# A change to a kernel

A Trainium2 kernel in raw Bass. Each change is traced through the code before it is run; then its result is given, and at the end why.

## The inputs

From the reference program:

~~~python
kernel_name = 'mk_macaron_d2_jaxref_r8_e40b61'
~~~

The reference program's inputs, by name, type and shape:

~~~text
L0_attn_x: float32 [4, 1024, 128]
L0_attn_wq: float32 [128, 16, 64]
L0_attn_bq: float32 [16, 64]
L0_attn_wk: float32 [128, 16, 64]
L0_attn_bk: float32 [16, 64]
L0_attn_wv: float32 [128, 16, 64]
L0_attn_bv: float32 [16, 64]
L0_attn_wo: float32 [16, 64, 128]
L0_attn_bo: float32 [128]
L0_ffn_Wq: float32 [128, 128]
L0_ffn_Wk_c: float32 [128, 32]
L0_ffn_Wv_c: float32 [128, 32]
L0_ffn_Wk: float32 [32, 128]
L0_ffn_Wv: float32 [32, 128]
L0_ffn_Wo: float32 [128, 128]
L0_ffn_W_shared_in: float32 [128, 512]
L0_ffn_W_shared_out: float32 [256, 128]
L0_ffn_W1_shared: float32 [128, 512]
L0_ffn_W2_experts: float32 [8, 256, 128]
L0_ffn_Wg_gate: float32 [128, 2]
L0_ffn_We_gate: float32 [128, 8]
L0_ffn_group_bias: float32 [2]
L0_ffn_expert_bias: float32 [8]
L0_ffn_norm1_w: float32 [128]
L0_ffn_norm2_w: float32 [128]
L1_attn_W_qkv: float32 [128, 3072]
L1_attn_b_qkv: float32 [3072]
L1_attn_W_out: float32 [1024, 128]
L1_attn_b_out: float32 [128]
L1_ffn_gate_w: float32 [14, 128]
L1_ffn_w1: float32 [14, 128, 256]
L1_ffn_b1: float32 [14, 256]
L1_ffn_w2: float32 [14, 256, 128]
L1_ffn_b2: float32 [14, 128]
~~~

## The kernel

This version passes the check below. Parts that the changes do not touch are left out, as marked.

~~~python
from contextlib import ExitStack
from itertools import count
import numpy as np
import concourse.bass as bass
from concourse import mybir
F32 = mybir.dt.float32
BF16 = mybir.dt.bfloat16
ALU = mybir.AluOpType
ACT = mybir.ActivationFunctionType
AX = mybir.AxisListType
P = 128
BATCH, SEQ, D = 4, 1024, 128
TOKENS = BATCH * SEQ
BT = 512
# ... lines 15 to 19 left out
GH = 4
NG = H0 // GH
# ... lines 22 to 25 left out
VW = 32
KT = SEQ // P
HID, E0, EPG = 256, 8, 4
GA = 2
H1, HD = 16, 64
NP = H1 // 2
# ... lines 32 to 34 left out
class Chain:
    def __init__(self, engine, sem, start=0):
        self.engine, self.sem, self.start, self.n = engine, sem, start, 0
    def tick(self, ins):
        ins.then_inc(self.sem, 1)
# ... lines 40 to 47 left out
def build(nc, a, out, upto=99):
    with ExitStack() as ctx:
        X = ctx.enter_context(nc.sbuf_tensor("X", [P, NT + TPB, D], F32))
# ... lines 51 to 53 left out
        PS = ctx.enter_context(nc.psum_tensor("PS", [P, 8, BT], F32))
# ... lines 55 to 75 left out
STAGES = count()
def stage(nc, ctx):
    number = next(STAGES)
# ... lines 79 to 81 left out
    def sem(name):
        if not sems:
            ctx.callback(clear)
        sems.append(nc.alloc_semaphore(f"{name}_{number}"))
# ... lines 86 to 90 left out
def start(nc, a, g):
    X, IDN, PW = g["X"], g["IDN"], g["PW"]
# ... lines 93 to 105 left out
def finish(nc, g, out):
    X = g["X"]
# ... lines 108 to 115 left out
def layernorm(nc, g):
    X, XN, XNT, IDN, PS, PW = (g[k] for k in ("X", "XN", "XNT", "IDN", "PS", "PW"))
    with ExitStack() as ctx:
# ... lines 119 to 128 left out
        with nc.Block() as block:
# ... lines 130 to 150 left out
            def _(pool):
                with pool.Fori(0, NBLK // 2) as it:
                    for u in range(2):
                        n = 2 * it + u
                        pool.wait_ge(s_mv, TPB * n + TPB)
                        pool.tensor_tensor(ve[:, u, :], mv[:, u, :, 1], eps[:, :], ALU.add).then_inc(s_ve, 1)
# ... lines 157 to 179 left out
def rope_project(nc, a, g):
    XNT, IDN, PS = g["XNT"], g["IDN"], g["PS"]
    DC = a["L0_ffn_Wk_c"].shape[1]
    with ExitStack() as ctx:
# ... lines 184 to 193 left out
        qk = sb("rp_qk", [P, 2, BT])
# ... lines 195 to 200 left out
        with nc.Block() as block:
# ... lines 202 to 248 left out
            def _(dve):
# ... lines 250 to 259 left out
                with dve.Fori(0, BATCH) as b:
                    for u in range(2):
# ... lines 262 to 269 left out
                        dve.tensor_tensor(qk[:, :, :], t1[:, :, :], t2[:, :, :], ALU.add).then_inc(s_qk, 1)
# ... lines 271 to 277 left out
            def _(act):
                with act.Fori(0, BATCH) as b:
                    for u in range(2):
# ... lines 281 to 289 left out
                        act.activation(parts[:, u, 0, :, :], qk[:, :, :], ACT.Copy).then_inc(s_h, 1)
                        act.wait_ge(s_qk, 2 * n + 2)
                        act.activation(parts[:, u, 1, :, :], res[:, :, :], ACT.Copy).then_inc(s_h, 1)
def rope_attention(nc, a, g):
    IDN, PS, QK, V, O = (g[k] for k in ("IDN", "PS", "QK", "V", "O"))
    ITERS = BATCH * NG
    STEPS = HALVES * KT
    PH = GH // 2
    TILES = PH * KT * HALVES
    LOADS = PH * (PARTS + 1)
    LATE = 3
    REST = [(1, c) for c in range(TILES // 2, TILES)]
    FIRST = [(0, c) for c in range(TILES)]
    BEGIN = [(1, c) for c in range(TILES // 2)]
    PRO = FIRST + BEGIN[:LATE] + [("turn", 0)] + BEGIN[LATE:]
    RING = REST + FIRST[:LATE] + [("turn", 1)] + FIRST[LATE:] + BEGIN[:LATE] + [("turn", 0)] + BEGIN[LATE:]
    assert len(RING) % 3 == 0
    with ExitStack() as ctx:
        sb, sem = stage(nc, ctx)
        Q = sb("ra_q", [P, 2, GH, SEQ], BF16)
        K = sb("ra_k", [P, 2, GH, SEQ], BF16)
# ... lines 311 to 320 left out
        s_mr = [[sem(f"ra_max_rows{p}_{u}") for u in range(2)] for p in range(2)]
# ... lines 322 to 333 left out
        with nc.Block() as block:
            @block.sync
            def _(sp):
# ... lines 337 to 347 left out
                def max_rows(ready, pair, u):
                    sp.wait_ge(s_mp, ready)
                    for i in range(PARTS):
                        sp.dma_start(Q[KMAX + i:KMAX + i + 1, u, PH * pair:PH * (pair + 1), :].rearrange(
                            "o j (t p) -> o (j t) p", p=P), mp[:, pair, u, i, :]).then_inc(s_mr[pair][u], 16)
# ... lines 353 to 369 left out
                sp.wait_ge(s_mr[0][0], 16 * PARTS * (ITERS // 2 + 1))
            @block.gpsimd
            def _(pool):
                def store(n, h, pairs=(0, 1)):
                    pool.wait_ge(s_of, 2 * n + h + 1)
                    for pair in pairs:
                        rows, half = slice(VW * PH * pair, VW * PH * (pair + 1)), (pair + h + 1) % 2
                        pool.dma_start(O[n + (1 if pair < h else 0), rows, half * BT:(half + 1) * BT],
                                       ot[rows, h, :]).then_inc(s_os[h], 16)
# ... lines 379 to 383 left out
                pool.wait_ge(s_os[0], 32 * (ITERS + 1))
                pool.wait_ge(s_os[1], 32 * ITERS + 16)
            @block.tensor
            def _(pe):
                def ring(number, place, use, n2, u):
                    if not isinstance(number, int) or number >= 3:
                        pe.wait_ge(s_max, number - 2)
                    if use[0] == "turn":
                        pe.wait_ge(s_mx, n2)
                        pe.transpose(PS[0:PH * KT, 5 + place % 3, 0:P], m[:, use[1], :], IDN[:, :]).then_inc(s_tile, 1)
                    else:
                        pair, c = use
                        j, t, h = PH * pair + c // (KT * HALVES), c // HALVES % KT, c % HALVES
                        pe.matmul(PS[:, 5 + place % 3, :], Q[0:KMAX, u, j, t * P:(t + 1) * P],
                                  K[0:KMAX, u, j, h * BT:(h + 1) * BT], start=True, stop=True).then_inc(s_tile, 1)
# ... lines 399 to 421 left out
                with pe.Fori(0, ITERS // 2) as it:
                    for u in range(2):
                        n = 2 * it + u
                        done = 0
                        for s in range(STEPS):
                            for pair in range(2):
                                if s == KT * pair:
                                    pe.wait_ge(s_mr[pair][u], 16 * PARTS * (it + 1))
                                scores(n, s, pair, u)
                                upto = len(RING) * (2 * s + pair + 1) // (2 * STEPS)
                                while done < upto:
                                    use = RING[done]
                                    if use in (FIRST[0], BEGIN[0]):
                                        pe.wait_ge(s_qk[use[0]][1 - u], 16 * LOADS * (it + 1 + u))
                                    ring(len(PRO) + len(RING) * n + done, len(PRO) + done, use,
# ... lines 437 to 443 left out
                for s in range(KT):
                    scores(ITERS, s, 1, 0)
                    if s == 1:
                        pe.wait_ge(s_of, 2 * ITERS + 1)
                    weigh((s - 1) % STEPS, 0 if s else 1, (1,) if s else (0, 1))
                pe.wait_ge(s_exp[1], STEPS * ITERS + KT)
                weigh(KT - 1, 0, (1,))
            @block.scalar
            def _(act):
# ... lines 453 to 462 left out
                def output(n, h, rows=slice(0, P)):
                    act.wait_ge(s_pv, STEPS * n + KT * h + 2)
                    act.wait_ge(s_os[h], 32 * n)
                    act.activation(ot[rows, h, :], PS[rows, 4, :], ACT.Copy).then_inc(s_of, 1)
                act.wait_ge(s_set, SETS)
                values(0, 16)
                with act.Fori(0, ITERS // 2) as it:
                    for u in range(2):
                        n = 2 * it + u
                        for s in range(STEPS):
# ... lines 473 to 476 left out
                            if s == KT + 4:
                                values(1 - u, 16 * (it + 1 + u))
                for s in range(KT):
                    exps(ITERS, s, 1)
                    if s == 0:
                        output(ITERS, 0)
                output(ITERS, 1, slice(VW * PH, P))
            @block.vector
            def _(dve):
                dve.memset(Q[64:128, :, :, :], 0.0).then_inc(s_set, 1)
                dve.memset(K[64:96, :, :, :], 0.0).then_inc(s_set, 1)
                dve.memset(K[96:128, :, :, :], 1.0).then_inc(s_set, 1)
                dve.memset(Q[0:64, 1, PH:GH, :], 0.0).then_inc(s_set, 1)
                dve.memset(K[0:64, 1, PH:GH, :], 0.0).then_inc(s_set, 1)
# ... lines 491 to 495 left out
                def read(number, place, use, passes, u, rows):
                    bank = 5 + place % 3
                    dve.wait_ge(s_tile, number + 1)
                    if use[0] == "turn":
                        pair = use[1]
                        dve.tensor_scalar(nm[:, :], PS[0:PH * KT, bank, 0:P], -1.0, None, ALU.mult).then_inc(s_max, 1)
                        dve.wait_ge(s_max, number + 1)
                        dve.wait_ge(s_mr[pair][u], rows)
                        ch = Chain(dve, s_ch, 3 * passes)
                        ch.link(dve.tensor_copy(mp[:, pair, u, 0, :], nm[:, :]))
                        ch.link(dve.tensor_tensor(nr[:, :], nm[:, :], mp[:, pair, u, 0, :], ALU.subtract))
                        ch.link(dve.tensor_copy(mp[:, pair, u, 1, :], nr[:, :]))
                        dve.tensor_tensor(mp[:, pair, u, 2, :], nr[:, :], mp[:, pair, u, 1, :],
                                          ALU.subtract).then_inc(s_mp, 1)
                    else:
                        pair, c = use
                        dve.tensor_reduce(mh[:, pair, c // HALVES, c % HALVES:c % HALVES + 1], PS[:, bank, :],
                                          AX.X, ALU.max).then_inc(s_max, 1)
                        if c == TILES - 1:
                            dve.wait_ge(s_max, number + 1)
                            dve.tensor_reduce(m[:, pair, :], mh[:, pair, :, :], AX.X, ALU.max).then_inc(s_mx, 1)
                for i, use in enumerate(PRO):
                    read(i, i, use, 0, 0, 0)
                with dve.Fori(0, ITERS // 2) as it:
                    for u in range(2):
                        n = 2 * it + u
                        for i, use in enumerate(RING):
                            second = use == ("turn", 1)
                            read(len(PRO) + len(RING) * n + i, len(PRO) + i, use, 2 * n + (1 if second else 2),
                                 u if second else 1 - u, 16 * PARTS * (it if second else it + u))
def broadcast_rows(ap, parts, n):
    return bass.AP(ap.tensor, ap.offset, [[0, parts], [1, n]])
def top2(dve, ch, p, w, lower, t1, t2, rank, n, e):
# ... lines 529 to 533 left out
    ch.link(dve.tensor_tensor(t2, t2, bc(lower, [[0, n], [e, e], [1, e]]), ALU.mult))
    ch.link(dve.tensor_tensor(t1, t1, t2, ALU.add))
    ch.link(dve.tensor_reduce(rank, t1, AX.X, ALU.add))
# ... lines 537 to 545 left out
def attention_output(nc, a, g, LG):
    XN, XNT, IDN, PS, PW, O = (g[k] for k in ("XN", "XNT", "IDN", "PS", "PW", "O"))
    G = GA + E0
    with ExitStack() as ctx:
# ... lines 550 to 570 left out
        with nc.Block() as block:
# ... lines 572 to 615 left out
            def _(dve):
                dve.wait_ge(s_w, 96)
                heads = PS[:, 0:TPB, :].rearrange("p j (h c) -> p (j h) c", c=VW)
                with dve.Fori(0, BATCH) as b:
                    for u in range(2):
# ... lines 621 to 627 left out
                        dve.tensor_tensor(y[:, :, :], PS[:, 5, :].rearrange("p (j c) -> p j c", j=TPB),
                                          XN[:, bass.ds(TPB * n, TPB), :], ALU.add).then_inc(s_y, 1)
                        dve.wait_ge(s_ss, TPB * (n + 1))
                        dve.tensor_scalar(ms[:, :], ss[:, :], 1.0 / D, RMS_EPS, ALU.mult, ALU.add).then_inc(s_ms, 1)
# ... lines 632 to 636 left out
                        dve.tensor_tensor(LG[:, bass.ds(TPB * n, TPB), :],
                                          PS[:, 7, 0:TPB * G].rearrange("p (j c) -> p j c", j=TPB),
                                          bc(gb[:, :], [[0, TPB], [1, G]]), ALU.add).then_inc(s_lg, 1)
# ... lines 640 to 658 left out
def route0(nc, a, LG, W):
    with ExitStack() as ctx:
# ... lines 661 to 676 left out
        with nc.Block() as block:
# ... lines 678 to 687 left out
            def _(dve):
# ... lines 689 to 697 left out
                ch.tick(dve.tensor_reduce(gs[:, :], ge[:, :, :], AX.X, ALU.add))
                ch.tick(dve.tensor_reduce(es[:, :], ee[:, :, :], AX.X, ALU.add))
                ch.link(dve.tensor_tensor(mg[:, :, 1], ge[:, :, 1], ge[:, :, 0], ALU.is_gt))
                ch.tick(dve.tensor_scalar(mg[:, :, 0], mg[:, :, 1], -1.0, 1.0, ALU.mult, ALU.add))
# ... lines 702 to 709 left out
def experts0(nc, a, g, W):
    X, XN, XNT, PS, PW = (g[k] for k in ("X", "XN", "XNT", "PS", "PW"))
# ... lines 712 to 714 left out
    with ExitStack() as ctx:
# ... lines 716 to 729 left out
        s_w, s_up, s_sg, s_h, s_dn, s_sh, s_ac, s_y, s_ss, s_ms, s_r, s_z, s_n2 = (
            sem("e0_" + n) for n in ("weights", "up_done", "silu_done", "hidden", "down_done", "shared_done", "combined",
                                     "y_ready", "squares", "mean", "rms", "z_ready", "norm_halved"))
        with nc.Block() as block:
# ... lines 734 to 785 left out
            def _(dve):
# ... lines 787 to 789 left out
                with dve.Fori(0, NBLK) as n:
# ... lines 791 to 795 left out
                    for j in range(TPB):
                        for x in range(E0):
# ... lines 798 to 801 left out
                            dve.scalar_tensor_tensor(
                                acc[:, j, :], PS[:, x // EB, x % EB * D:(x % EB + 1) * D], W[:, TPB * n + j, x:x + 1],
                                acc[:, j, :] if x else XN[:, TPB * n + j, :], ALU.mult, ALU.add).then_inc(s_ac, 1)
                    dve.wait_ge(s_ac, E0 * TPB * (n + 1))
                    dve.wait_ge(s_sh, n + 1)
                    dve.tensor_tensor(y[:, :, :], PS[:, 2, :].rearrange("p (j c) -> p j c", j=TPB), acc[:, :, :],
                                      ALU.add).then_inc(s_y, 1)
                    dve.wait_ge(s_ss, TPB * (n + 1))
                    dve.tensor_scalar(ms[:, :], ss[:, :], 1.0 / D, RMS_EPS, ALU.mult, ALU.add).then_inc(s_ms, 1)
                    dve.wait_ge(s_r, n + 1)
                    for j in range(TPB):
                        dve.scalar_tensor_tensor(z[:, j, :], y[:, j, :], r[:, j:j + 1], n2[:, :],
                                                 ALU.mult, ALU.mult).then_inc(s_z, 1)
                    dve.wait_ge(s_z, TPB * (n + 1))
                    dve.tensor_tensor(X[:, bass.ds(TPB * n, TPB), :], X[:, bass.ds(TPB * n, TPB), :], z[:, :, :],
                                      ALU.add)
def linear_attention(nc, a, g):
    X, XNT, IDN, PS = (g[k] for k in ("X", "XNT", "IDN", "PS"))
    C = H1 * HD
    CB = C // BT
    PB = BT // P
    with ExitStack() as ctx:
# ... lines 824 to 831 left out
        rows = sb("la_rows", [P, NP // PB, VW])
# ... lines 833 to 848 left out
        (s_w, s_one, s_x, s_pj, s_rd, s_ex, s_re, s_km, s_kv, s_ks, s_kst, s_ksm, s_gm, s_g, s_q, s_eq, s_qm, s_dn, s_de,
         s_z, s_zb, s_zq, s_o, s_oT, s_t, s_add) = (sem("la_" + n) for n in (
             "weights", "ones", "x_ready", "projected", "psum_read", "exp_k", "relu_k", "k_ready", "kv_done", "kv_masked",
             "sums_turned", "sums_masked", "g_done", "g_copied", "q_done", "exp_relu_q", "q_ready", "denominators",
             "eps_added", "z_ready", "z_spread", "q_scaled", "output", "output_copied", "output_turned", "added"))
        with nc.Block() as block:
            @block.sync
            def _(sp):
# ... lines 857 to 866 left out
                sp.dma_start(rows[:, :, :], a["c_rows"]).then_inc(s_w, 16)
# ... lines 868 to 870 left out
            def _(pe):
                pe.wait_ge(s_w, 11 * 16)
                pe.wait_ge(s_one, 1)
                with pe.Fori(0, BATCH) as b:
                    pe.wait_ge(s_x, b + 1)
                    def project(t):
                        pe.wait_ge(s_rd, 2 * (KT * b + t))
                        for k, w in enumerate((wk, wv)):
# ... lines 879 to 907 left out
                    for c in range(HALVES):
# ... lines 909 to 919 left out
                        pe.wait_ge(s_z, n + 1)
# ... lines 921 to 935 left out
            def _(act):
                act.wait_ge(s_w, 11 * 16)
                with act.Fori(0, BATCH) as b:
# ... lines 939 to 949 left out
                    for c in range(HALVES):
                        n = HALVES * b + c
                        for p in range(NP):
# ... lines 953 to 955 left out
                            act.activation(eq[:, p % 2, :], PS[:, p % 2, :], ACT.Exp, bias=bq[:, p:p + 1]).then_inc(s_eq, 1)
                            act.activation(rq[:, p % 2, :], PS[:, p % 2, :], ACT.Relu, bias=bq[:, p:p + 1]).then_inc(s_eq, 1)
                        act.wait_ge(s_o, n + 1)
                        act.activation(oT[:, :], PS[:, 7, :], ACT.Identity, bias=bo[:, 0:1]).then_inc(s_oT, 1)
            @block.vector
            def _(dve):
                dve.memset(ones[:, :], 1.0).then_inc(s_one, 1)
                dve.wait_ge(s_w, 11 * 16)
                with dve.Fori(0, BATCH) as b:
                    for t in range(KT + 1):
                        i = KT * b + t
                        if t < KT:
                            dve.wait_ge(s_pj, 2 * i + 1)
                            dve.tensor_tensor(tk[:, t % 2, :].rearrange("p (k c) -> p k c", k=CB), PS[:, 0:CB, :],
                                              bkv[:, 0, :].rearrange("p (k c) -> p k c", k=CB), ALU.add).then_inc(s_rd, 1)
                            dve.wait_ge(s_pj, 2 * i + 2)
                            dve.wait_ge(s_kv, i - 1) if t >= 2 else dve.wait_ge(s_kv, KT * b)
                            dve.tensor_tensor(vt[:, t % 2, :].rearrange("p (k c) -> p k c", k=CB), PS[:, CB:2 * CB, :],
                                              bkv[:, 1, :].rearrange("p (k c) -> p k c", k=CB), ALU.add).then_inc(s_rd, 1)
                        if t:
                            dve.wait_ge(s_rd, 2 * i)
                            dve.wait_ge(s_re, i)
                            dve.scalar_tensor_tensor(km[:, (t - 1) % 2, :], ek[:, (t - 1) % 2, :], 1.0,
                                                     km[:, (t - 1) % 2, :], ALU.min, ALU.add).then_inc(s_km, 1)
# ... lines 980 to 984 left out
                    dve.tensor_tensor(ksm[:, :, :].rearrange("p (k q) c -> p k q c", q=PB),
                                      PS[:, 0, 0:NP * VW].rearrange("p (k q c) -> p k q c", q=PB, c=VW),
                                      bc(rows[:, :, :], [[VW, NP // PB], [0, PB], [1, VW]]), ALU.mult).then_inc(s_ksm, 1)
                    for c in range(HALVES):
                        n = HALVES * b + c
                        for p in range(NP):
# ... lines 991 to 993 left out
                            dve.scalar_tensor_tensor(qm[:, p, :], eq[:, p % 2, :], 1.0, rq[:, p % 2, :],
                                                     ALU.min, ALU.add).then_inc(s_qm, 1)
                        dve.wait_ge(s_dn, n + 1)
                        dve.tensor_scalar(de[:, :], PS[:, 4, :], LIN_EPS, None, ALU.add).then_inc(s_de, 1)
                        dve.wait_ge(s_de, n + 1)
                        dve.reciprocal(z[:, :], de[:, :]).then_inc(s_z, 1)
# ... lines 1000 to 1003 left out
                        dve.tensor_tensor(X[:, bass.ds(TPB * n, TPB), :], X[:, bass.ds(TPB * n, TPB), :],
                                          PS[:, 3, :].rearrange("p (j c) -> p j c", j=TPB), ALU.add).then_inc(s_add, 1)
# ... lines 1006 to 1013 left out
def gates1(nc, a, g, LG):
    XNT, IDN, PS = (g[k] for k in ("XNT", "IDN", "PS"))
    with ExitStack() as ctx:
# ... lines 1017 to 1020 left out
        s_w, s_t, s_g, s_x, s_l, s_r = (sem("g1_" + n) for n in ("weights", "turned", "gates", "x_ready", "logits", "read"))
        with nc.Block() as block:
# ... lines 1023 to 1027 left out
            def _(pe):
# ... lines 1029 to 1031 left out
                with pe.Fori(0, NBLK // 2) as it:
                    for u in range(2):
                        n = 2 * it + u
# ... lines 1035 to 1041 left out
            def _(act):
                act.wait_ge(s_t, 1)
                act.activation(gT[:, :], PS[:, 7, 0:E1], ACT.Copy).then_inc(s_g, 1)
                with act.Fori(0, NBLK // 2) as it:
                    for u in range(2):
                        n = 2 * it + u
# ... lines 1048 to 1050 left out
            def _(dve):
                dve.drain().then_inc(s_r, 1)
                with dve.Fori(0, NBLK // 2) as it:
                    for u in range(2):
                        n = 2 * it + u
# ... lines 1056 to 1058 left out
def route1(nc, a, LG, W):
    with ExitStack() as ctx:
# ... lines 1061 to 1070 left out
        with nc.Block() as block:
# ... lines 1072 to 1080 left out
            def _(dve):
# ... lines 1082 to 1086 left out
                ch.link(dve.tensor_reduce(gs[:, :], p[:, :, :], AX.X, ALU.add))
# ... lines 1088 to 1091 left out
                ch.link(dve.tensor_reduce(gs[:, :], W[:, :, :], AX.X, ALU.add))
# ... lines 1093 to 1095 left out
def experts1(nc, a, g, W):
    X, XN, XNT, PS = (g[k] for k in ("X", "XN", "XNT", "PS"))
    FT = F1 // P
    with ExitStack() as ctx:
# ... lines 1100 to 1109 left out
        with nc.Block() as block:
# ... lines 1111 to 1149 left out
            def _(act):
                act.wait_ge(s_w, 80)
                with act.Fori(0, NBLK) as n:
                    for e in range(E1):
                        i = E1 * n + e
                        act.wait_ge(s_dn, i - 1 if e >= 2 else E1 * n)
                        for f in range(FT):
                            act.wait_ge(s_up, FT * i + f + 1)
                            act.activation(hh[:, e % 2, f, :], PS[:, FT * (e % 2) + f, :], ACT.Gelu,
                                           bias=b1[:, e, f:f + 1]).then_inc(s_h, 1)
            @block.vector
            def _(dve):
                dve.wait_ge(s_w, 80)
                with dve.Fori(0, NBLK) as n:
                    for e in range(E1):
                        for k in range(2):
                            if k:
                                dve.wait_ge(s_dn, E1 * n + e + 1)
                            for j in range(TPB):
                                if e or k:
                                    dve.wait_ge(s_ac, adds * n + TPB * (2 * e + k - 1) + j + 1)
                                dve.scalar_tensor_tensor(
                                    acc[:, j, :], PS[:, 4 + e % 2, j * P:(j + 1) * P] if k else b2[:, e, :],
                                    W[:, TPB * n + j, e:e + 1], acc[:, j, :] if e or k else XN[:, TPB * n + j, :],
                                    ALU.mult, ALU.add).then_inc(s_ac, 1)
# ... lines 1175 to 1178 left out
                    dve.scalar_tensor_tensor(xb, acc[:, :, :], 0.5, xb, ALU.mult, ALU.add).then_inc(s_x, 1)
# ... lines 1180 to 1186 left out
def causal_attention(nc, a, g, YT):
    XNT, IDN, PS = (g[k] for k in ("XNT", "IDN", "PS"))
    ITERS = BATCH * NP
    C = H1 * HD
    STEPS = [(qc, kt) for qc in range(HALVES) for kt in range(TPB * (qc + 1))]
    NS = len(STEPS)
    TILES = [(h, t, c) for h in range(2) for t in range(KT) for c in range(t // TPB + 1)]
    VTILES = [range(0, 3), range(3, 6), range(6, KT)]
    PREP = ([("q", 0), ("q", 1), ("k", 0), ("k", 1)] + [("v", i) for i in range(len(VTILES))]
            + [("t", i) for i in range(len(TILES))] + [("m", 0)])
    OUT = {2: ("z", 1), 4: ("y", 1), TPB + 2: ("z", 0), TPB + 4: ("y", 0)}
    CHUNKS = 4
    ADDS = [sum(kt > 0 for _, kt in STEPS[:s]) for s in range(NS + 1)]
# ... lines 1200 to 1212 stand in the diff
        sb, sem = stage(nc, ctx)
        w = sb("ca_w", [P, 2, 3, P])
        bqk = sb("ca_bqk", [P, 2, 2])
        bv = sb("ca_bv", [P, 2, P])
        wo = sb("ca_wo", [P, 2, D])
        tri = sb("ca_tri", [P, 3, P])
        trb = sb("ca_trb", [P, 3, P], BF16)
        ones = sb("ca_ones", [P, HD])
        xs = sb("ca_xs", [P, 2, SEQ])
        Q = sb("ca_q", [P, 2, 2, SEQ])
        K = sb("ca_k", [P, 2, 2, SEQ])
        qb = sb("ca_qb", [P, 2, SEQ], BF16)
        kb = sb("ca_kb", [P, SEQ], BF16)
        VA = sb("ca_v", [P, 2, KT, P])
        PR = sb("ca_p", [P, 3, 2, BT])
        S = sb("ca_s", [P, 2, 2, BT])
        ot = sb("ca_ot", [P, BT])
        su = sb("ca_su", [P, BT])
        z = sb("ca_z", [P, BT])
        on = sb("ca_on", [P, BT])
        mh = sb("ca_mh", [P, 2 * KT, HALVES])
        m = sb("ca_m", [P, 2 * KT])
        nm = sb("ca_nm", [2 * KT, P])
        s_wl = [sem(f"ca_w_loaded{u}") for u in range(2)]
# ... lines 1237 to 1247 stand in the diff
        def behind(n, qc):
# ... lines 1249 to 1254 stand in the diff
                sp.dma_start(tri[:, :, :], a["c_masks"]).then_inc(s_c, 16)
                wout = a["L1_attn_W_out"].rearrange("(p c) f -> p c f", p=NP)
                wqkv = a["L1_attn_W_qkv"].rearrange("f (t p c) -> p f t c", t=3, p=NP)
                bias = a["L1_attn_b_qkv"].rearrange("(t p c) -> p c t", t=3, p=NP)
                def load(n, u):
                    sp.dma_start(w[:, u, :, :], wqkv[n]).then_inc(s_wl[u], 16)
                    sp.dma_start(bqk[:, u, :], bias[n, :, 0:2], allow_slow_non_contiguous=True).then_inc(s_wl[u], 16)
                    row = bias[n, :, 2:3]
                    sp.dma_start(bv[:, u, :], bass.AP(row.tensor, row.offset, [[0, P], [1, P]])).then_inc(s_wl[u], 16)
                def max_rows(reads, u):
                    sp.wait_ge(s_rd, reads)
                    for h in range(2):
                        sp.dma_start(Q[HD * (1 - h):HD * (1 - h) + 1, u, h, :].rearrange("o (t p) -> o t p", p=P),
                                     nm[KT * h:KT * (h + 1), :]).then_inc(s_mr[u], 16)
                load(0, 0)
                load(1, 1)
                max_rows(PRO, 0)
                with sp.Fori(0, ITERS // 2) as it:
                    for u in range(2):
                        n = 2 * it + u
                        sp.wait_ge(s_rd, PRO + USES * n)
                        load((n + 2) % NP, u)
                        sp.dma_start(wo[:, u, :], wout[n % NP]).then_inc(s_wo[u], 16)
                        max_rows(number(n, ("m", 0)) + 1, 1 - u)
                for u in range(2):
                    sp.wait_ge(s_wl[u], 48 * (ITERS // 2 + 1))
                    sp.wait_ge(s_mr[u], 32 * (ITERS // 2 + 1 - u))
            @block.tensor
            def _(pe):
                def turn(num, place, use, u, rd_k):
                    kind, i = use
                    bank = 5 + place % 3
                    if not isinstance(num, int) or num >= 3:
                        pe.wait_ge(s_rd, num - 2)
                    if kind in "qk":
                        mm = pe.matmul(PS[:, bank, :], w[:, u, "qk".index(kind), :], xs[:, u, i * BT:(i + 1) * BT],
                                       start=True, stop=True)
                    elif kind == "v":
                        for j, t in enumerate(VTILES[i]):
                            mm = pe.matmul(PS[:, bank, j * P:(j + 1) * P], xs[:, u, t * P:(t + 1) * P], w[:, u, 2, :],
                                           start=True, stop=True)
                    elif kind == "t":
                        if i == 0:
                            pe.wait_ge(s_rd, rd_k)
                        h, t, c = TILES[i]
                        width = min(BT, (t + 1) * P - c * BT)
                        diagonal = c == t // TPB
                        mm = pe.matmul(PS[:, bank, 0:width], qb[:, h, t * P:(t + 1) * P], kb[:, c * BT:c * BT + width],
                                       start=True, stop=not diagonal)
                        if diagonal:
                            mm = pe.matmul(PS[:, bank, width - P:width], trb[:, 0, :], trb[:, 1, :], start=False, stop=True)
                    elif kind == "m":
                        mm = pe.transpose(PS[0:2 * KT, bank, 0:P], m[:, :], IDN[:, :])
                    elif kind == "z":
                        for h in range(2):
                            mm = pe.matmul(PS[HD * h:HD * (h + 1), bank, :], ones[:, :], S[:, i, h, :], start=True,
                                           stop=True, skip_group_check=True)
                    else:
                        mm = pe.matmul(PS[:, bank, :], wo[:, u, :], on[:, :], start=True, stop=True)
                    mm.then_inc(s_ring, 1)
# ... lines 1315 to 1317 left out
                def scores(n, s, u):
                    qc, kt = STEPS[s]
                    off, diagonal = span(s), kt >= qc * TPB
                    pe.wait_ge(s_exp, NS * n + s)
                    for h in range(2):
                        bank = 2 * (s % 2) + h
                        mm = pe.matmul(PS[:, bank, off:BT], K[:, u, h, kt * P:(kt + 1) * P],
                                       Q[:, u, h, qc * BT + off:(qc + 1) * BT], start=True, stop=not diagonal)
                        if diagonal:
                            mm = pe.matmul(PS[:, bank, off:off + P], trb[:, 0, :], trb[:, 2, :], start=False, stop=True)
                    mm.then_inc(s_st, 1)
                def weigh(n, s, u):
                    qc, kt = STEPS[s]
                    off, last = span(s), s + 1 == NS or STEPS[s + 1][0] != qc
                    if kt == 0:
                        pe.wait_ge(s_ot, HALVES * n + qc)
                    pe.wait_ge(s_exp, NS * n + s + 2)
                    for h in range(2):
                        mm = pe.matmul(PS[HD * h:HD * (h + 1), 4, off:BT], VA[:, u, kt, HD * h:HD * (h + 1)],
                                       PR[:, s % 3, h, off:BT], start=(kt == 0), stop=last, skip_group_check=True)
                    mm.then_inc(s_pv, 1)
                pe.wait_ge(s_c, 16)
                pe.wait_ge(s_set, SETS)
                pe.wait_ge(s_wl[0], 48)
                pe.wait_ge(s_x, 1)
                for i, use in enumerate(PREP):
                    if use[0] == "m":
                        pe.wait_ge(s_mx, 1)
                    turn(i, i, use, 0, PREP.index(("k", 1)) + 1)
                with pe.Fori(0, ITERS // 2) as it:
                    for u in range(2):
                        n = 2 * it + u
                        for s in range(NS):
                            if s == 0:
                                pe.wait_ge(s_mr[u], 32 * (it + 1))
                            scores(n, s, u)
                            for i, use in enumerate(RING[s] + [None]):
                                if s and i == len(RING[s]) // 2:
                                    weigh(n, s - 1, u)
                                if use is None:
                                    continue
                                kind, half = use
                                if use == ("q", 0):
                                    pe.wait_ge(s_wl[1 - u], 48 * (it + 1 + u))
                                    pe.wait_ge(s_x, n + 2)
                                elif kind == "m":
                                    pe.wait_ge(s_mx, n + 2)
                                elif kind == "z":
                                    pe.wait_ge(s_sum, added(n, half))
                                elif kind == "y":
                                    pe.wait_ge(s_on, behind(n, half) + 1)
                                    pe.wait_ge(s_wo[(u - half) % 2], 16 * (it + 1 - (half if u == 0 else 0)))
                                of_last = kind in "zy" and half == 1
                                buffers = u if kind in "zy" and half == 0 else 1 - u
                                assert of_last or kind not in "zy" or buffers == u
                                turn(number(n, use), PRO + PLACE[use], use, buffers, number(n, ("k", 1)) + 1)
                        weigh(n, NS - 1, u)
                pe.wait_ge(s_sum, added(ITERS, 1))
                turn(PRO + USES * ITERS, PRO, ("z", 1), 1, 0)
                pe.wait_ge(s_on, behind(ITERS, 1) + 1)
                turn(PRO + USES * ITERS + 1, PRO + 1, ("y", 1), 1, 0)
            @block.scalar
            def _(act):
                act.drain().then_inc(s_exp, 1)
                act.wait_ge(s_c, 16)
                for n1 in range(2):
                    act.activation(xs[:, n1, :], XNT[:, 0:SEQ], ACT.Copy).then_inc(s_x, 1)
                def output(n, qc, steps):
# ... lines 1386 to 1392 stand in the diff
                        for s in range(NS):
                            qc, kt = STEPS[s]
                            off = max(0, kt * P - qc * BT)
                            act.wait_ge(s_st, NS * n + s + 1)
                            act.wait_ge(s_pv, NS * n + s)
                            act.wait_ge(s_sum, ADDS[NS] * n + (ADDS[s - 2] + 2 if s >= 2 else 2 - (2 - s)))
                            act.activation(PR[:, s % 3, :, off:BT], PS[:, 2 * (s % 2):2 * (s % 2) + 2, off:BT],
                                           ACT.Exp, scale=float(HD) ** -0.5).then_inc(s_exp, 1)
                            if kt == 0:
# ... lines 1402 to 1407 stand in the diff
                                act.wait_ge(s_ring, PRO + USES * n)
                                act.activation(xs[:, u, :], XNT[:, bass.ds(SEQ * ((n + 2) % ITERS // NP), SEQ)],
                                               ACT.Copy).then_inc(s_x, 1)
                        output(n, 1, NS)
            @block.gpsimd
            def _(pool):
                pool.wait_ge(s_set, SETS)
                pool.drain().then_inc(s_sum, 2)
                with pool.Fori(0, ITERS) as n:
                    for s, (qc, kt) in enumerate(STEPS):
                        off = max(0, kt * P - qc * BT)
                        if kt == 0:
                            continue
                        pool.wait_ge(s_exp, NS * n + s + 2)
                        if kt == 1:
                            pool.wait_ge(s_first, HALVES * n + qc + 1)
                        else:
                            pool.wait_ge(s_sum, ADDS[NS] * n + ADDS[s] + 2)
                        pool.tensor_tensor(S[:, qc, :, off:BT], S[:, qc, :, off:BT], PR[:, s % 3, :, off:BT],
# ... lines 1427 to 1435 stand in the diff
                    dve.memset(K[upper, u, 0, :], 1.0).then_inc(s_set, 1)
                    dve.memset(K[lower, u, 1, :], 1.0).then_inc(s_set, 1)
                dve.memset(qb[upper, 0, :], 0.0).then_inc(s_set, 1)
                dve.memset(qb[lower, 1, :], 0.0).then_inc(s_set, 1)
                dve.memset(ones[:, :], 1.0).then_inc(s_set, 1)
                dve.memset(S[:, 1, :, :], 1.0).then_inc(s_set, 1)
                dve.memset(mh[:, :, :], -3e38)
                dve.memset(ot[:, :], 0.0)
                dve.memset(wo[:, 1, :], 0.0)
                dve.memset(YT[:, :, :], 0.0).then_inc(s_set, 1)
                dve.wait_ge(s_c, 16)
# ... lines 1447 to 1467 stand in the diff
                                                PS[:, bank, 0:len(t) * P].rearrange("p (j c) -> p j c", j=len(t)),
                                                bc(bv[:, u, :], [[0, len(t)], [1, P]]), ALU.add)
                    elif kind == "t":
                        h, t, c = TILES[i]
                        width = min(BT, (t + 1) * P - c * BT)
                        ins = dve.tensor_reduce(mh[:, h * KT + t, c:c + 1], PS[:, bank, 0:width], AX.X, ALU.max)
                    elif kind == "m":
                        dve.wait_ge(*rows)
                        ins = dve.tensor_scalar(nm[:, :], PS[0:2 * KT, bank, 0:P], -1.0, None, ALU.mult)
                    elif kind == "z":
                        ins = dve.tensor_copy(su[:, :], PS[:, bank, :])
                    else:
                        dve.wait_ge(s_rd, num)
                        y = YT[:, (n + NP - 1) // NP if i else n // NP + 1, i * BT:(i + 1) * BT]
                        ins = dve.tensor_tensor(y, y, PS[:, bank, :], ALU.add)
                    ins.then_inc(s_rd, 1)
                def invert(num, past, chunk):
                    if chunk < CHUNKS:
                        cols = slice(chunk * BT // CHUNKS, (chunk + 1) * BT // CHUNKS)
                        dve.wait_ge(s_rd, num + 1)
                        dve.reciprocal(z[:, cols], su[:, cols]).then_inc(s_z, 1)
                    else:
                        dve.wait_ge(s_z, CHUNKS * (past + 1))
                        dve.wait_ge(s_ot, past)
                        dve.tensor_tensor(on[:, :], ot[:, :], z[:, :], ALU.mult).then_inc(s_on, 1)
                def maxima(num):
                    dve.wait_ge(s_rd, num)
                    dve.tensor_reduce(m[:, :], mh[:, :, :], AX.X, ALU.max).then_inc(s_mx, 1)
                dve.wait_ge(s_wl[0], 48)
                for i, use in enumerate(PREP):
                    if use[0] == "m":
                        maxima(i)
                    read(i, i, use, 0, 0, (s_set, SETS))
                with dve.Fori(0, ITERS // 2) as it:
                    for u in range(2):
                        n = 2 * it + u
                        for s in range(NS):
                            for use in RING[s]:
                                if use == ("q", 0):
# ... lines 1507 to 1513 stand in the diff
                                        invert(number(n, z_use), behind(n, z_use[1]), chunk)
                read(PRO + USES * ITERS, PRO, ("z", 1), 1, ITERS)
                for chunk in range(CHUNKS + 1):
                    invert(PRO + USES * ITERS, behind(ITERS, 1), chunk)
                read(PRO + USES * ITERS + 1, PRO + 1, ("y", 1), 1, ITERS)
def causal_output(nc, a, g, YT):
    X, IDN, PS = (g[k] for k in ("X", "IDN", "PS"))
    with ExitStack() as ctx:
        sb, sem = stage(nc, ctx)
        bo = sb("co_bo", [P, 1])
        yb = sb("co_yb", [P, 2, BT])
        s_c, s_y, s_t, s_a = (sem("co_" + n) for n in ("bias", "y_biased", "y_turned", "added"))
        with nc.Block() as block:
# ... lines 1527 to 1532 left out
            def _(act):
                act.wait_ge(s_c, 16)
                with act.Fori(0, BATCH) as b:
                    for u in range(2):
                        act.wait_ge(s_t, 2 * b)
                        act.activation(yb[:, u, :], YT[:, b + 1, u * BT:(u + 1) * BT], ACT.Identity,
                                       bias=bo[:, 0:1]).then_inc(s_y, 1)
# ... lines 1540 to 1550 left out
            def _(dve):
                with dve.Fori(0, BATCH) as b:
                    for u in range(2):
# ... lines 1554 to 1556 left out
                        dve.tensor_tensor(xb, xb, PS[:, u, :].rearrange("p (j c) -> p j c", j=TPB),
                                          ALU.add).then_inc(s_a, 1)
def constants():
# ... lines 1560 to 1564 left out
    rows = np.zeros((P, NP // pb, VW), np.float32)
    for h in range(2):
        for p in range(NP):
            spread[32 * (p % pb) + 2 * (p // pb) + h, p, h * HD:(h + 1) * HD] = 1.0
        for k in range(NP // pb):
            rows[h * HD:(h + 1) * HD, k, 2 * k + h] = 1.0
    return {
# ... lines 1572 to 1575 left out
        "c_rows": rows,
        "c_blocks": np.kron(np.eye(2, dtype=np.float32), np.ones((HD, HD), np.float32)),
# ... lines 1578 to 1587 left out
def kernel(**inputs):
# ... lines 1589 to 1592 left out
    for name, value in [(n, inputs[n]) for n in _INS] + list(constants().items()):
        array = np.ascontiguousarray(value)
        arrays[f"in_{name}"] = array
        args[name] = nc.dram_tensor(f"in_{name}", array.shape, mybir.dt.from_np(array.dtype), kind="ExternalInput").ap()
    out = nc.dram_tensor("out_0_dram", [BATCH, SEQ, D], F32, kind="ExternalOutput").ap()
# ... lines 1598 to 1600 left out
~~~

## The check

Each version is built for the chip and then run in the instruction-level simulator with its race detector on. The run must end, and the outputs must be finite and agree with the reference within bounds. A version can fail by a data race, a semaphore race, a deadlock, NaN or inf, wrong values, a read of memory that it has not written, or a refusal by the build. The simulator fills memory that was never written with NaN and refuses most reads of bytes that still belong to an earlier tile. The race detector takes semaphore waits and drains, with what follows from them, as order. Queue order serves between TensorE's matmuls and transposes, except in the row-tile case below; on another engine it does not order a compute instruction's write after an earlier compute instruction's read, whatever the distance. It also counts as data races, when nothing orders them, two engines on one PSUM bank and 32-partition quadrant, reads included; two matmuls from different row tiles of one tiling mode into one bank and quadrant; and two Pool instructions in which different Q7 cores both read or both write the same 16 partitions, the cores being counted from each operand's start partition. A wait on an engine's compute instruction covers its earlier compute instructions. Most reads of SBUF or PSUM bytes last written under another tensor's name are refused, padding included.

## Change 1, to the kernel above

~~~diff
--- before.py
+++ after.py
@@ -1200,13 +1200,14 @@
     LEAD = 2
     RING, at = [], 0
     for s in range(NS):
-        upto = min(len(PREP) * (s + 1) // (NS - LEAD), len(PREP))
-        RING.append(([OUT[s]] if s in OUT else []) + PREP[at:upto])
+        upto = min((len(PREP) - 1) * (s + 1) // (NS - LEAD), len(PREP) - 1)
+        RING.append(([OUT[s]] if s in OUT else []) + (PREP[-1:] if s == NS - LEAD else []) + PREP[at:upto])
         at = upto
     USES = sum(map(len, RING))
     PRO = len(PREP)
     PLACE = {use: i for i, use in enumerate(x for uses in RING for x in uses)}
     AT = {i: use for use, i in PLACE.items()}
+    QKS = PREP[:4]
     assert USES % 3 == 0
     assert all(PLACE["y", i] - PLACE["z", i] > CHUNKS + 1 for i in range(2))
     with ExitStack() as ctx:
@@ -1237,11 +1238,11 @@
         s_mr = [sem(f"ca_max_rows{u}") for u in range(2)]
         s_wo = [sem(f"ca_wo_loaded{u}") for u in range(2)]
         (s_c, s_set, s_x, s_ring, s_rd, s_mx, s_st, s_exp, s_pv, s_ot,
-         s_first, s_sum, s_z, s_on) = (
+         s_full, s_first, s_sum, s_z, s_on) = (
             sem("ca_" + n) for n in (
                 "constants", "set", "x_ready", "ring_filled", "ring_read", "m_ready", "scores_ready",
                 "exp_done", "pv_done", "o_copied",
-                "first_exps", "exps_added", "z_ready", "o_divided"))
+                "qk_copied", "first_exps", "exps_added", "z_ready", "o_divided"))
         SETS = 14
         def number(n, use):
             return PRO + USES * n + PLACE[use]
@@ -1249,6 +1250,7 @@
             return HALVES * n if qc else HALVES * n + 1
         def added(n, qc):
             return ADDS[NS] * n + (0 if qc else ADDS[TPB]) + 2
+        lower, upper = slice(0, HD), slice(HD, P)
         with nc.Block() as block:
             @block.sync
             def _(sp):
@@ -1386,7 +1388,17 @@
                     act.wait_ge(s_pv, NS * n + steps + 2)
                     act.wait_ge(s_on, HALVES * n + qc + 1)
                     act.activation(ot[:, :], PS[:, 4, :], ACT.Copy).then_inc(s_ot, 1)
+                def read(num, place, use, u):
+                    kind, i = use
+                    t = "qk".index(kind)
+                    act.wait_ge(s_ring, num + 1)
+                    for h, rows in enumerate((lower, upper)):
+                        ins = act.activation((Q, K)[t][rows, u, h, i * BT:(i + 1) * BT], PS[rows, 5 + place % 3, :],
+                                             ACT.Identity, bias=bqk[rows, u, t:t + 1])
+                    ins.then_inc(s_full, 1)
                 act.wait_ge(s_set, SETS)
+                for i, use in enumerate(QKS):
+                    read(i, i, use, 0)
                 with act.Fori(0, ITERS // 2) as it:
                     for u in range(2):
                         n = 2 * it + u
@@ -1402,6 +1414,9 @@
                                 act.wait_ge(s_ring, number(n, ("z", qc)) + 1 - (0 if qc else USES))
                                 act.wait_ge(s_exp, NS * n + s + 2)
                                 act.activation(S[:, qc, :, :], PR[:, s % 3, :, :], ACT.Copy).then_inc(s_first, 1)
+                            for use in RING[s]:
+                                if use in QKS:
+                                    read(number(n, use), PRO + PLACE[use], use, 1 - u)
                             if s == TPB:
                                 output(n, 0, TPB)
                             if s == NS - 2:
@@ -1427,9 +1442,6 @@
                                            ALU.add).then_inc(s_sum, 1)
             @block.vector
             def _(dve):
-                def half(q, u, h, i, rows):
-                    return q[rows, u, h, i * BT:(i + 1) * BT]
-                lower, upper = slice(0, HD), slice(HD, P)
                 for u in range(2):
                     dve.memset(Q[upper, u, 0, :], 0.0).then_inc(s_set, 1)
                     dve.memset(Q[lower, u, 1, :], 0.0).then_inc(s_set, 1)
@@ -1447,21 +1459,16 @@
                 dve.tensor_copy(trb[:, :, :], tri[:, :, :]).then_inc(s_set, 1)
                 dve.wait_ge(s_set, SETS)
                 dve.drain().then_inc(s_pv, 2)
-                def read(num, place, use, u, n, rows=None):
+                def read(num, place, use, u, n, rows=None, qks=0):
                     kind, i = use
                     bank = 5 + place % 3
                     dve.wait_ge(s_ring, num + 1)
-                    if kind in "qk":
-                        t = "qk".index(kind)
-                        full = (Q, K)[t]
+                    if use in QKS:
+                        dve.wait_ge(s_full, qks + QKS.index(use) + 1)
+                        cols = slice(i * BT, (i + 1) * BT)
                         for h, r in enumerate((lower, upper)):
-                            dve.tensor_scalar(half(full, u, h, i, r), PS[r, bank, :], bqk[r, u, t:t + 1], None, ALU.add)
-                            if kind == "q":
-                                ins = dve.tensor_scalar(qb[r, h, i * BT:(i + 1) * BT], PS[r, bank, :], bqk[r, u, t:t + 1],
-                                                        None, ALU.add)
-                        if kind == "k":
-                            ins = dve.tensor_scalar(kb[:, i * BT:(i + 1) * BT], PS[:, bank, :], bqk[:, u, t:t + 1],
-                                                    None, ALU.add)
+                            ins = dve.tensor_copy(qb[r, h, cols] if kind == "q" else kb[r, cols],
+                                                  (Q if kind == "q" else K)[r, u, h, cols])
                     elif kind == "v":
                         t = VTILES[i]
                         ins = dve.tensor_tensor(VA[:, u, t[0]:t[-1] + 1, :],
@@ -1507,7 +1514,8 @@
                                     dve.wait_ge(s_wl[1 - u], 48 * (it + 1 + u))
                                 if use[0] == "m":
                                     maxima(number(n, use))
-                                read(number(n, use), PRO + PLACE[use], use, 1 - u, n, (s_mr[u], 32 * (it + 1)))
+                                read(number(n, use), PRO + PLACE[use], use, 1 - u, n, (s_mr[u], 32 * (it + 1)),
+                                     len(QKS) * (n + 1))
                                 for chunk in range(CHUNKS + 1):
                                     z_use = AT.get(PLACE[use] - 1 - chunk)
                                     if z_use and z_use[0] == "z":
~~~

### Trace

1. The hunks, in order.
- Hunk 1: `RING` spreads `PREP[:-1]` over the steps and puts `("m", 0)` at step `NS - LEAD`; adds `QKS = PREP[:4]`.
- Hunk 2: new semaphore `s_full`.
- Hunk 3: `lower, upper` move to function scope.
- Hunk 4: new ScalarE `read`: PSUM banks 5 to 7 into `Q`, `K` with bias `bqk`, incrementing `s_full`; four calls before the loop.
- Hunk 5: the same `read` in ScalarE's loop, after the step's exp, into buffer `1 - u`.
- Hunk 6: `half` removed from VectorE.
- Hunk 7: VectorE's q/k branch waits on `s_full` and copies `Q`/`K` into `qb`/`kb`; it no longer reads PSUM or `bqk`.
- Hunk 8: the loop passes `qks = 4 * (n + 1)`.

2. Numbers. The definitions of `TPB` and `HALVES` are left out; `BT / P = 4` and `SEQ / BT = 2` fit their uses. `NS = 4 + 8 = 12`. `TILES` has 2 × (4 + 8) = 24 entries, so `PREP` has 4 + 3 + 24 + 1 = 32, `PRO = 32`, and `ITERS = 32`. The new `upto = min(31 * (s + 1) // 10, 31)` runs 3, 6, 9, 12, 15, 18, 21, 24, 27, 31, 31, 31. Places: s0 holds q0, q1, k0 (0 to 2); s1 k1, v0, v1 (3 to 5); s2 z1 (6) and 7 to 9; s3 10 to 12; s4 y1 (13) and 14 to 16; s5 17 to 19; s6 z0 (20) and 21 to 23; s7 24 to 26; s8 y0 (27) and 28 to 30; s9 31 to 34; s10 m (35); s11 nothing. `USES = 36`, divisible by 3, and y − z = 7 > 5 for both halves, so both asserts hold. The inversion chunks land on places 7 to 11 and 21 to 25, all present.

3. Moving `m`. It remains the last use, `number(n, m) = 32 + 36n + 35`, so the Sync wait `number(n, ("m", 0)) + 1` keeps its value. TensorE at s10 has `len(RING[s]) // 2 = 0`: `weigh(n, 9)`, then `s_mx >= n + 2`. VectorE's `maxima(number)` needs only tiles up to place 34, issued in s9. No cycle forms here.

4. Counts of `s_full`. The prologue gives 1 to 4, and VectorE with `qks = 0` waits 1 to 4. In the loop n = 0 waits 5 to 8, n = 15 waits 65 to 68, and n = 31 waits 129 to 132, matching ScalarE's four increments per trip. One engine increments it, so every value has a single source.

5. Is a ring bank refilled while ScalarE reads it? TensorE waits `s_rd >= num - 2`, the VectorE read of use `num - 3`. That increment now follows `dve.wait_ge(s_full, ...)`, and `s_full` sits on ScalarE's second activation, which covers the first. For n = 0, q0 is number 32, bank 5 + 32 % 3 = 7; k1, number 35, reuses bank 7 after `s_rd >= 33`. ScalarE's read follows `act.wait_ge(s_ring, num + 1)`. VectorE no longer touches those banks for q/k, so the `s_full` wait closes the bank question.

6. Deadlock in the loop? At s0 ScalarE runs exp(n, 0), then waits `s_ring` for q0, q1, k0. TensorE issues those after `scores(n, 0)`; `weigh` is skipped for s = 0. They need `s_rd` of places 33 to 35 of the trip before, `s_wl`, and `s_x >= n + 2`, given at s10 of trip n − 1. At s1 TensorE issues `scores(n, 1)` (needs `s_exp >= 12n + 1`, already met), then k1, which needs VectorE's copy of q0, hence ScalarE's s0 read. ScalarE's exp(n, 1) needs `s_pv >= 12n + 1` and its read of k1 follows. The `kt == 0` wait at s0 is for z0 of the earlier trip. Every wait points backwards.

7. Writes of `Q`, `K` in buffer `1 - u` against earlier readers. TensorE's scores of trip n − 1 read that buffer and precede q0 of trip n on TensorE, so `s_ring >= num + 1` covers them. VectorE's copies from that buffer in trip n − 2 are covered through TensorE's `s_rd` waits ahead of that `s_ring` increment. The max-row DMA writes row 64 for h = 0 and row 0 for h = 1, outside `lower`/h = 0 and `upper`/h = 1. Scores of trip n + 1 wait `s_mr`, issued after `s_rd >= number(n, m) + 1`, which comes after VectorE's `s_full` waits. The chain is complete.

8. `bqk`, now read by ScalarE. The load is ordered through TensorE: `pe.wait_ge(s_wl[0], 48)` in the prologue and `s_wl[1 - u]` at q0, both before the `s_ring` increment that ScalarE waits for. The reload in trip n writes buffer u after `sp.wait_ge(s_rd, PRO + USES * n)`, which covers all VectorE reads of trip n − 1 and, through `s_full`, ScalarE's bias reads of that buffer. For n = 0 the value 32 covers the prologue.

9. `qb`, `kb`. The copies write `qb[lower, 0]`, `qb[upper, 1]` and both halves of `kb`: head 0 on rows 0 to 63, head 1 on 64 to 127, the same contents as before. The other `qb` halves keep their memset zeros. Writes follow `dve.wait_ge(s_ring, num + 1)`, which covers the previous trip's t matmuls. The first tile waits `s_rd >= number(n, ("k", 1)) + 1`, covering all four copies. The bytes read are exactly those ScalarE wrote under `Q`/`K`.

10. Values and operands. Identity with a pointer bias gives PSUM plus bias in fp32, the form `causal_output` uses; bias, input and output start on the same partition, 0 or 64. The bf16 copy rounds the same fp32 sum, and it feeds only the maxima. The Trainium skill, page "ScalarE: Activation LUTs", says identity is in every table set, so it sits beside Exp without a switch. The fp32 SBUF copy can enter a 2-port mode; the Trainium skill, page "VectorE: DVE Perf Modes", warns of a hang after an instruction with two SBUF inputs in different quadrants. The printed `on = ot * z` has both inputs at partition 0, so no such instruction precedes it.

11. Neighbours and removed waits. ScalarE's adjacent instructions write `PR`, `S`, `ot` and `xs`, none shared with `read`. Its two activations write disjoint rows. The removed VectorE block held no waits; `s_ring` stays in front. The prologue reads follow the `xs` copies that TensorE needs for `s_x >= 1`, and `act.wait_ge(s_set, SETS)` orders the memsets.

12. Weighing. No fault turned up in the printed lines. The riskiest new access is ScalarE's read of banks 5 to 7, whose release still travels on `s_rd`; `dve.wait_ge(s_full, qks + QKS.index(use) + 1)` closes it. The forecast is a pass.

Verdict before the run: it passes the check (chance of passing: 88 in 100).

### Result

The version passed the check.

## Why change 1 passed

A near version failed with a data race:

~~~text
PsumBankConflict: PSUM bank conflict (core 0): Activation READ(PS) and the earlier DVE READ(PS) both use PSUM bank 5, partitions 0-31, and nothing orders them: the earlier instruction is DVE instruction #5274 and engine Activation is only synchronized with DVE instructions through #5273.
[cut]
~~~

From that version to this one (the hunks that bear on the fault; 4 others are left out):

~~~diff
--- before.py
+++ after.py
@@ -1464,17 +1460,14 @@
                 dve.wait_ge(s_set, SETS)
                 dve.drain().then_inc(s_pv, 2)
-                def read(num, place, use, u, n, rows=None):
+                def read(num, place, use, u, n, rows=None, qks=0):
                     kind, i = use
                     bank = 5 + place % 3
                     dve.wait_ge(s_ring, num + 1)
-                    if kind in "qk":
-                        t = "qk".index(kind)
+                    if use in QKS:
+                        dve.wait_ge(s_full, qks + QKS.index(use) + 1)
+                        cols = slice(i * BT, (i + 1) * BT)
                         for h, r in enumerate((lower, upper)):
-                            if kind == "q":
-                                ins = dve.tensor_scalar(qb[r, h, i * BT:(i + 1) * BT], PS[r, bank, :], bqk[r, u, t:t + 1],
-                                                        None, ALU.add)
-                        if kind == "k":
-                            ins = dve.tensor_scalar(kb[:, i * BT:(i + 1) * BT], PS[:, bank, :], bqk[:, u, t:t + 1],
-                                                    None, ALU.add)
+                            ins = dve.tensor_copy(qb[r, h, cols] if kind == "q" else kb[r, cols],
+                                                  (Q if kind == "q" else K)[r, u, h, cols])
                     elif kind == "v":
                         t = VTILES[i]
@@ -1522,5 +1515,6 @@
                                 if use[0] == "m":
                                     maxima(number(n, use))
-                                read(number(n, use), PRO + PLACE[use], use, 1 - u, n, (s_mr[u], 32 * (it + 1)))
+                                read(number(n, use), PRO + PLACE[use], use, 1 - u, n, (s_mr[u], 32 * (it + 1)),
+                                     len(QKS) * (n + 1))
                                 for chunk in range(CHUNKS + 1):
                                     z_use = AT.get(PLACE[use] - 1 - chunk)
~~~

The weak place is ring banks 5 to 7, where ScalarE now reads the q/k projections. The Trainium skill, page "PSUM — Partial Sum Buffer", states the rule: two engines on one bank and quadrant at once collide, read against read included. The message agrees with it.

In the near version VectorE's q/k branch still ran `dve.tensor_scalar(qb[r, h, ...], PS[r, bank, :], ...)` behind only `dve.wait_ge(s_ring, num + 1)`. ScalarE's `read` waits for the same value, so both engines were released onto the bank together and neither waited for the other. The message names an Activation READ and a DVE READ on bank 5, partitions 0-31. The pair is likely the prologue's `("q", 0)`: place 0, bank 5 + 0 % 3 = 5, rows `lower`.

The kernel before the change had the same VectorE lines, but VectorE was the ring's sole reader.

In the passing version the branch leaves PSUM and copies from `Q`/`K` in SBUF. `dve.wait_ge(s_full, qks + QKS.index(use) + 1)` puts that copy after ScalarE's write. It also puts the `s_rd` increment, which lets TensorE refill the bank, after ScalarE's read. `len(QKS) * (n + 1)` keeps the count right in the loop: 5 to 8 at n = 0, 129 to 132 at n = 31. A run on the chip: not run.

The trace in hindsight. Step 5 decided it: VectorE is off the banks for q/k, and `s_full` stands in front of `s_rd`. The numbers of steps 2, 4, 5 and 6 recount correctly. One claim in step 10 is false: "PSUM plus bias in fp32, the form `causal_output` uses". That activation reads `YT` in SBUF; the printed Identity from PSUM with a pointer bias is the `oT` line of `linear_attention`. Step 2 inferred `TPB` = 4 and `HALVES` = 2 from their uses, the definitions being left out, and the numbers of steps 3, 5, 6 and 8 rest on those values. The pass settles the build, the counts and the absence of a deadlock in the simulator. The hang question of step 10 concerns the chip.

To carry over. When part of a PSUM evacuation moves to a second engine, check that the two engines never read the same bank and quadrant behind one shared producer wait. Check also that the semaphore which frees the bank for TensorE follows the new reader.
